# A change to a kernel

A Trainium2 kernel in Tile for eight cores. Each change is traced through the code before it is run; then its result is given, and at the end why.

## The inputs

From the reference program:

~~~python
kernel_name = 'mk_metaformer_d1_conv_nhwc256_r2_0e5ce5'
~~~

The reference program's inputs, by name, type and shape, before any split over the cores:

~~~text
x: bfloat16 [1, 192, 192, 128]
L0_conv_l_pair: bfloat16 [1, 192, 192, 128]
L0_conv_protein_pair: bfloat16 [1, 192, 192, 128]
L0_conv_inter_pair: bfloat16 [1, 192, 192, 128]
L0_conv_z_mask: bfloat16 [1, 192, 192]
L0_conv_ln_g: bfloat16 [128]
L0_conv_ln_b: bfloat16 [128]
L0_conv_lnc_g: bfloat16 [64]
L0_conv_lnc_b: bfloat16 [64]
L0_conv_Wg1: bfloat16 [128, 64]
L0_conv_bg1: bfloat16 [64]
L0_conv_Wg2: bfloat16 [128, 64]
L0_conv_bg2: bfloat16 [64]
L0_conv_Wg3: bfloat16 [128, 64]
L0_conv_bg3: bfloat16 [64]
L0_conv_W1: bfloat16 [128, 64]
L0_conv_b1: bfloat16 [64]
L0_conv_W2: bfloat16 [128, 64]
L0_conv_b2: bfloat16 [64]
L0_conv_W3: bfloat16 [128, 64]
L0_conv_b3: bfloat16 [64]
L0_conv_Wend: bfloat16 [128, 128]
L0_conv_bend: bfloat16 [128]
L0_conv_Wsum: bfloat16 [64, 128]
L0_conv_bsum: bfloat16 [128]
L0_ffn_Wr: bfloat16 [128, 8]
L0_ffn_br: bfloat16 [8]
L0_ffn_W1: bfloat16 [8, 128, 256]
L0_ffn_b1: bfloat16 [8, 256]
L0_ffn_W2: bfloat16 [8, 256, 128]
L0_ffn_b2: bfloat16 [8, 128]
L0_ffn_gamma: bfloat16 [128]
L0_ffn_beta: bfloat16 [128]
~~~

## The kernel

This version passes the check below. Parts that the changes do not touch are left out, as marked.

~~~python
import concourse.bass as bass
import concourse.tile as tile
from concourse import mybir
from concourse.libnrt import PhysicalAddress, logical_to_physical_core_id
from concourse.kernels.custom_comms.operand import get_peer_info
from concourse.masks import make_identity
A = mybir.ActivationFunctionType
ALU = mybir.AluOpType
AX = mybir.AxisListType
BF = mybir.dt.bfloat16
F32 = mybir.dt.float32
I32 = mybir.dt.int32
RG = [list(range(8))]
MAGIC = float(0x5F3759DF)
NTOK = 192 * 192
# ... lines 16 to 25 left out
def kernel(tc, ins, outs):
    nc = tc.nc
    V, S, P, T, SP = nc.vector, nc.scalar, nc.gpsimd, nc.tensor, nc.sync
# ... lines 29 to 33 left out
    ):
        wk = tc.sbuf_pool(name="work", bufs=2)
        wk_cm, wk = wk, wk.__enter__()
# ... lines 37 to 39 left out
            tile = staticmethod(lambda sh, dt, name, tag: smp.tile(sh, dt, name=name, tag=tag, bufs=2 if tag == "tr" else 1))
        class _St:
            tile = staticmethod(lambda sh, dt, name, tag: smp.tile(sh, dt, name=name, tag="st", bufs=1))
        trp, stp = _Tr, _St
        def mm(n=128, name="mm"):
            return mmp.tile([128, 2, 512], F32, name=name, tag="mm")
        ident = cst.tile([128, 128], BF, name="ident")
# ... lines 47 to 51 left out
        def load_row(v, u, nm):
            t = wk.tile([128, 2, 6, 128], BF, name=nm, tag="nat", bufs=4)
            SP.dma_start(
# ... lines 55 to 57 left out
        def load_col(v, u, nm, perm):
            t = wk.tile([96, 2, 8, 128], BF, name=nm, tag="nat", bufs=4)
            if perm:
                for hi in range(2):
                    SP.dma_start(out=t[:, hi], in_=v[:, 8 * u:8 * u + 8, :].rearrange(
                        "(a h b) k c -> h a b k c", h=2, b=4)[hi])
# ... lines 64 to 109 stand in the diff
        ind2 = cst.tile([128, 2], BF, name="ind2")
# ... lines 111 to 166 stand in the diff
            y = wk.tile([128, 64], F32, name="nwy", tag="nwy", bufs=2)[:, :n]
            t = wk.tile([128, 64], F32, name="nwt", tag="nwt", bufs=2)[:, :n]
            w = wk.tile([128, 64], F32, name="nww", tag="nww", bufs=2)[:, :n]
            return [
                lambda: S.activation(m2, m, A.Square),
                lambda: V.scalar_tensor_tensor(v, e2, eps, m2, ALU.add, ALU.subtract),
            ] + rsqrt_steps(v, y, t, w, dst, gain)
        def rsqrt_steps(v, y, t, w, dst, gain=1.0):
            return [
                lambda: V.tensor_scalar(t.bitcast(I32), v.bitcast(I32), 1, None, ALU.logical_shift_right),
                lambda: V.tensor_scalar(y.bitcast(I32), t.bitcast(I32), -1.0, MAGIC, ALU.mult, ALU.add),
                lambda: V.scalar_tensor_tensor(t, y, 1.0, y, ALU.mult, ALU.mult),
                lambda: V.tensor_tensor(t, t, v, ALU.mult),
                lambda: V.tensor_scalar(w, t, 0.375 * gain, -1.25 * gain, ALU.mult, ALU.add),
# ... lines 181 to 189 stand in the diff
                f()
        GX = (1.0 + 1e-5) ** -0.5
        EX = 1e-11 / (1.0 + 1e-5)
        def bcast(rs, h, name):
            bc = trp.tile([128, 768], BF, name=name, tag="bc")
            for a in range(6):
                T.transpose(bc[:, 128 * a:128 * a + 128], rs[:, h, a:a + 1].to_broadcast([128, 128]), ident[:])
            return bc
# ... lines 198 to 201 left out
        def gate(xs, gi, vi, dst):
            G = mm(name="G")
            W = mm(name="Vv")
            for j in range(2):
                for h in range(2):
                    c0 = 768 * h + 384 * j
                    T.matmul(G[64 * h:64 * h + 64, j, 0:384], wc[:, 64 * gi:64 * gi + 64], xs[:, c0:c0 + 384],
                             start=True, stop=True)
            for j in range(2):
                for h in range(2):
                    c0 = 768 * h + 384 * j
# ... lines 213 to 216 left out
            V.scalar_tensor_tensor(dst.rearrange("p (j n) -> p j n", j=2), W[:, :, 0:384], colb[:, vi:vi + 1],
                                   sg[:], ALU.add, ALU.mult)
            main_op()
        d_ab1 = big.tile([96, 2, 8, 192], BF, name="d_ab1", offset=0)
        d_ab2 = big.tile([96, 2, 8, 192], BF, name="d_ab2", offset=6144)
        d_pp = big.tile([96, 2, 8, 192], BF, name="d_pp", offset=12288)
        d_lp = big.tile([96, 2, 8, 192], BF, name="d_lp", offset=18432)
        recv = big.tile([128, 12, 192], BF, name="recv", offset=73728)
        ssum = big.tile([9, 8], F32, name="ssum", offset=96768)
        shared = [d_ab1, d_ab2, d_pp, d_lp, recv, ssum]
        with tc.collective(replica_groups=RG, shared_outs=[t[:] for t in shared], sems=7) as cc:
            sems = cc.sems
            xraw = big.tile([128, 6, 768], BF, name="xraw", offset=78336)
# ... lines 230 to 242 stand in the diff
            nats, raws, rss, xss, sts, items, later = {}, {}, {}, {}, {}, [], []
            def load(t, u):
                if t == 0:
                    return x_nat[u]
                if t == 3:
                    return load_row(ipv, u, f"ip_nat{u}")
                return load_col((lpv, ppv)[t - 1], u, f"nat{t}_{u}", t == 2)
            def stage_a(i):
                t, u, h = i // 6, i % 6 // 2, i % 2
# ... lines 252 to 270 stand in the diff
                if i >= 9 and i % 2:
                    P.tensor_tensor(sqs[i][:], raws[i], raws[i], ALU.mult)
                else:
                    V.tensor_tensor(sqs[i][:], raws[i], raws[i], ALU.mult)
                    main_op()
            def stage_st(i):
                t = i // 6
                if i % 6 == 0:
                    sts[t] = stp.tile([128, 36, 2], F32, name="st", tag="st")
                for a in range(6):
                    c = 6 * (i % 6) + a
                    T.matmul(sts[t][:, c, 0:1], raws[i][:, a * 128:(a + 1) * 128], inv[:], start=True, stop=True)
# ... lines 283 to 303 left out
            def send_units(dst, src, u, sem):
                n = 0
                for h in range(2):
                    n += cc.remote_dma_broadcast_einops(
                        dst[32 * u:32 * u + 32, h],
                        src[64 * h:64 * h + 64, u].rearrange("c (k n) -> c k n", k=4),
                        remote_sem=sem, rearrange="R (S c) k n -> S (R k) c n")
                return n
            tot = {1: 0, 2: 0, 0: 0}
            def g_ab1(u):
                ab1 = wk.tile([128, 768], BF, name="ab1", tag="ab1", bufs=2)
                gate(xss[0, u], 0, 1, ab1[:])
                def mask():
                    P.tensor_tensor(s_ab1[:, u], ab1[:], m_hc[:, u], ALU.mult)
                    tot[0] += send_units(d_ab1, s_ab1, u, sems[0])
                    if u == 2:
                        cc.wait_inc(sems[0], tot[0], acquire=[d_ab1[:]])
                later.append(mask)
            def g_ab2(u, hr):
# ... lines 323 to 339 left out
                def send():
# ... lines 341 to 346 left out
                    n = cc.remote_dma_broadcast_einops(d_ab2[:], s_ab2m[:], remote_sem=sems[1],
                                                       rearrange="R p h S f -> S p h R f")
                    cc.wait_inc(sems[1], n, acquire=[d_ab2[:]])
                if u == 2 and hr == 1:
                    later.append(send)
            def g_col(t, u):
                if u == 0:
                    s_g[t] = wk.tile([128, 3, 768], BF, name=f"s_c{t}", tag="s_gate", bufs=2)
                dst, sem = (d_lp, sems[3]) if t == 1 else (d_pp, sems[2])
                gate(xss[t, u], 0 if t == 1 else 2, 1 if t == 1 else 3, s_g[t][:, u])
                def send():
                    if t == 2:
                        tot[t] += send_units(dst, s_g[t], u, sem)
                    elif u == 2:
                        for h in range(2):
                            tot[t] += cc.remote_dma_broadcast_einops(
                                dst[:, h], s_g[t][64 * h:64 * h + 64].rearrange("c u (k n) -> c (u k) n", k=4),
                                remote_sem=sem, rearrange="R (S c) k n -> S (R k) c n")
                    if u == 2:
                        cc.wait_inc(sem, tot[t], acquire=[dst[:]])
# ... lines 367 to 371 left out
            def g_ip(u):
                gip = wk.tile([128, 768], BF, name="gip", tag="gip", bufs=2)
                gate(xss[3, u], 0, 1, gip[:])
                later.append(lambda: P.tensor_tensor(abip[:, u], abip[:, u], gip[:], ALU.mult))
            def g_e(b):
                E = mm(name="E")
                for j in range(2):
                    c0 = 768 * b + 384 * j
                    T.matmul(E[:, j, 0:384], wc[:, 384:512], xs_x[:, c0:c0 + 384], start=True, stop=True)
                S.activation(gm[:, b].rearrange("p (j n) -> p j n", j=2), E[:, :, 0:384], A.Sigmoid,
                             bias=colb[:, 6:7])
            def stage_c(t, u):
                if t == 0:
                    return [lambda: g_ab1(u), lambda: g_ab2(u, 0), lambda: g_ab2(u, 1)]
# ... lines 386 to 398 stand in the diff
                        f()
                    if items:
                        items.pop(0)()
                    elif idle and (0, 2) in xss and i > LAG + 8:
                        idle.pop(0)()
                    if 0 <= i - LAG < 24:
                        stage_b(i - LAG)
                    if i < 24:
                        stage_sq(i)
# ... lines 408 to 525 stand in the diff
                for a in range(6):
                    for h in range(2):
                        T.transpose(bc[64 * h:64 * h + 64, 128 * a:128 * a + 128],
# ... lines 529 to 571 stand in the diff
                    T.matmul(Xp[:, j, 0:384], ones[0:1, :], beta3[:].rearrange("o a b -> o (a b)"), start=True, stop=False)
                    for a in range(3):
                        q = 3 * j + a
                        T.matmul(Xp[:, j, 128 * a:128 * a + 128], x1[b][:].rearrange("p (t a) -> p a t", a=6)[:, q], ident[:],
                                 start=False, stop=a == 2)
                x1b[b] = wk.tile([128, 768], BF, name=f"x1b{b}", bufs=1)
                S.copy(x1b[b][:].rearrange("p (j n) -> p j n", j=2), Xp[:, :, 0:384])
            stot = cst.tile([9, 1], F32, name="stot")
            V.tensor_reduce(stot[:], ssum[:], AX.X, ALU.add)
            lg = stp.tile([128, 8], F32, name="lg", tag="st")
            T.matmul(lg[:], stot[:].to_broadcast([9, 128]), rmat[:], start=True, stop=True)
# ... lines 583 to 609 left out
            V.tensor_tensor(tw[:, 5:6], sm[:, 49:50], sm[:, 48:49], ALU.subtract)
            S.activation(tw[:, 6:7], tw[:, 5:6], A.Exp, scale=tw[:, 4:5])
            V.tensor_scalar(tw[:, 7:8], tw[:, 6:7], 1.0, None, ALU.add)
            V.reciprocal(tw[:, 2:3], tw[:, 7:8])
            V.tensor_tensor(tw[:, 3:4], tw[:, 6:7], tw[:, 2:3], ALU.mult)
# ... lines 615 to 618 left out
            for k, e in enumerate(es):
                V.tensor_copy(w1s[:, k], w1c[:].rearrange("p (e f) -> p e f", e=8)[:, bass.ds(e, 1), :].rearrange("p o f -> p (o f)"))
                V.tensor_copy(b1s[:, k], b1c[:].rearrange("p (e h) -> p e h", h=2)[:, bass.ds(e, 1), :].rearrange("p o f -> p (o f)"))
# ... lines 622 to 629 stand in the diff
            for k in range(2):
                V.tensor_scalar(wd2[:, k:k + 1], iot[:], idf[0:8, k:k + 1], tw[0:8, 2 + k:3 + k], ALU.is_equal, ALU.mult)
            wd = cst.tile([8, 1], BF, name="wd")
            V.tensor_tensor(wd[:], wd2[:, 0:1], wd2[:, 1:2], ALU.add)
# ... lines 634 to 669 left out
                v = wk.tile([128, 64], F32, name="nwv", tag="nwv", bufs=3)
# ... lines 671 to 682 left out
        with tc.collective(replica_groups=RG, shared_outs=[t[:] for t in alls], sems=6) as cc:
            gsem = cc.sems
            ov = out[:, :, :, :].rearrange("b (r v) s c -> (b r) (v s c)", v=24).rearrange(
                "r (w p n) -> w p r n", w=6, p=128)
            for arm in tc.SwitchCoreId([mybir.EngineType.Pool, mybir.EngineType.SP], n=128):
# ... lines 688 to 692 left out
                if r != 0:
                    dst = core(0)
                    mask = get_peer_info(arm.pa, dst).peer_dma_mask
                    for b in range(6):
                        cc.remote_dma(alls[b][:, r, :], ot[b][:], remote_sem=gsem[b], pid=dst.pnc,
                                      routing_id=dst.rid, dma_engine_mask=mask)
                else:
                    cc.wait_entry_barrier(synchronizes=[])
# ... lines 701 to 703 left out
                    for b in range(6):
                        cc.wait_inc(gsem[b], n, acquire=[alls[b][:]])
# ... lines 706 to 709 left out
~~~

## The check

Each version is built for the chip and then run in the instruction-level simulator with its race detector on. The run must end, and the outputs must be finite and agree with the reference within bounds. A version can fail by a data race, a semaphore race, a deadlock, NaN or inf, wrong values, a read of memory that it has not written, or a refusal by the build. The simulator fills memory that was never written with NaN and refuses most reads of bytes that still belong to an earlier tile. Tile gives a tile its slot at its first write; tiles of one tag take their slots in the order in which the code first writes them, while other ready work may be reordered; a deadlock over slots is found when the kernel is built.

## Change 1, to the kernel above

~~~diff
--- before.py
+++ after.py
@@ -64,46 +64,22 @@
                 return t
             SP.dma_start(out=t[:], in_=v[:, 8 * u:8 * u + 8, :].rearrange("(i p) k c -> p i k c", p=96))
             return t
+        ET = mybir.EngineType
         x_nat = [load_row(xv, u, f"x_nat{u}") for u in range(3)]
-        mrow = cst.tile([1, 24 * 192], BF, name="mrow")
-        SP.dma_start(out=mrow[:], in_=ins["L0_conv_z_mask"][:, :, :].rearrange("b r s -> b (r s)"))
-        mnat = cst.tile([24, 192], BF, name="mnat")
-        SP.dma_start(out=mnat[:], in_=ins["L0_conv_z_mask"][:, :, :].rearrange("b r s -> (b r) s"))
         wraw = big.tile([128, 512], BF, name="wraw", offset=53760)
         rows = cst.tile([1, 1408], BF, name="rows")
         offs = {}
         pos = 0
-        wnames = ["Wg1", "W1", "Wg2", "W2", "Wg3", "W3", "Wend"]
-        for n in wnames:
-            w = ins["L0_conv_" + n]
-            wd = w.shape[1]
-            S.dma_start(out=wraw[:, pos:pos + wd], in_=w[:, :])
-            pos += wd
-        pos = 0
-        for n in ["L0_conv_bg1", "L0_conv_b1", "L0_conv_bg2", "L0_conv_b2", "L0_conv_bg3", "L0_conv_b3",
-                  "L0_conv_bend", "L0_conv_ln_g", "L0_conv_ln_b", "L0_conv_lnc_g", "L0_conv_lnc_b",
-                  "L0_conv_bsum", "L0_ffn_gamma", "L0_ffn_beta", "L0_ffn_br"]:
-            b = ins[n]
-            wd = b.shape[0]
-            (P if "ln" in n or "bg" in n else S).dma_start(out=rows[:, pos:pos + wd], in_=b[:].unsqueeze(0))
+        for n in ["L0_conv_ln_g", "L0_conv_ln_b", "L0_conv_lnc_g", "L0_conv_lnc_b", "L0_conv_bg1", "L0_conv_b1",
+                  "L0_conv_bg2", "L0_conv_b2", "L0_conv_bg3", "L0_conv_b3", "L0_conv_bend", "L0_conv_bsum"]:
+            wd = ins[n].shape[0]
+            P.dma_start(out=rows[:, pos:pos + wd], in_=ins[n][:].unsqueeze(0))
             offs[n] = (pos, wd)
             pos += wd
         def row(n):
             o, w = offs[n]
             return rows[:, o:o + w]
-        m_hc = big.tile([128, 3, 768], BF, name="m_hc", offset=49152)
-        for h in range(2):
-            SP.dma_start(
-                out=m_hc[64 * h:64 * h + 64],
-                in_=ins["L0_conv_z_mask"][:, :, :].rearrange(
-                    "b (u h k) s -> h b u (k s)", u=3, h=2)[h].to_broadcast([64, 3, 768]))
-        wsraw = cst.tile([64, 128], BF, name="wsraw")
-        S.dma_start(out=wsraw[:], in_=ins["L0_conv_Wsum"][:, :])
-        cmat = cst.tile([128, 128], BF, name="cmat")
-        V.tensor_scalar(cmat[:], ident[:], 1.0 / 128, None, ALU.subtract)
-        cmat64 = cst.tile([64, 64], BF, name="cmat64")
-        V.tensor_scalar(cmat64[:], ident[0:64, 0:64], 1.0 / 64, None, ALU.subtract)
-        ones = cst.tile([8, 128], BF, name="ones")
+        ones = cst.tile([128, 128], BF, name="ones")
         V.memset(ones[:], 1.0)
         inv = cst.tile([128, 1], BF, name="inv")
         V.memset(inv[:], 1.0 / 128)
@@ -111,56 +87,88 @@
         V.memset(ind2[:], 0.0)
         V.memset(ind2[0:64, 0:1], 1.0 / 64)
         V.memset(ind2[64:128, 1:2], 1.0 / 64)
-        pc = stp.tile([128, 512], F32, name="pc", tag="st")
-        for j, n in enumerate(["L0_conv_ln_g", "L0_conv_ln_b"]):
-            T.matmul(pc[:, j:j + 1], row(n), ones[0:1, 0:1], start=True, stop=True)
-        for j, n in enumerate(["L0_conv_lnc_g", "L0_conv_lnc_b"]):
-            T.matmul(pc[0:64, 2 + j:3 + j], row(n), ones[0:1, 0:1], start=True, stop=True)
+        warm = cst.tile([128, 8], F32, name="warm")
+        S.activation(warm[:, 0:1], inv[:], A.Sigmoid)
+        cmat = cst.tile([128, 128], BF, name="cmat")
+        V.tensor_scalar(cmat[:], ident[:], 1.0 / 128, None, ALU.subtract)
+        cmat64 = cst.tile([64, 64], BF, name="cmat64")
+        V.tensor_scalar(cmat64[:], ident[0:64, 0:64], 1.0 / 64, None, ALU.subtract)
+        pwm = trp.tile([128, 1024], BF, name="pwm", tag="tr")
+        for k in range(16):
+            T.transpose(pwm[:, 128 * (k % 8):128 * (k % 8) + 128], ident[:], ident[:])
+        pos = 0
+        for n in ["Wg1", "W1", "Wg2", "W2", "Wg3", "W3", "Wend"]:
+            w = ins["L0_conv_" + n]
+            wd = w.shape[1]
+            S.dma_start(out=wraw[:, pos:pos + wd], in_=w[:, :])
+            pos += wd
+        mnat = cst.tile([24, 192], BF, name="mnat")
+        SP.dma_start(out=mnat[:], in_=ins["L0_conv_z_mask"][:, :, :].rearrange("b r s -> (b r) s"))
+        wsraw = cst.tile([64, 128], BF, name="wsraw")
+        SP.dma_start(out=wsraw[:], in_=ins["L0_conv_Wsum"][:, :])
+        m_hc = big.tile([128, 3, 768], BF, name="m_hc", offset=49152)
+        for h in range(2):
+            SP.dma_start(
+                out=m_hc[64 * h:64 * h + 64],
+                in_=ins["L0_conv_z_mask"][:, :, :].rearrange(
+                    "b (u h k) s -> h b u (k s)", u=3, h=2)[h].to_broadcast([64, 3, 768]))
         lncol = cst.tile([128, 4], F32, name="lncol")
-        V.tensor_copy(lncol[:, 0:2], pc[:, 0:2])
-        V.tensor_copy(lncol[0:64, 2:4], pc[0:64, 2:4])
         lnb = cst.tile([128, 2], BF, name="lnb")
-        V.tensor_copy(lnb[:, 0:1], pc[:, 1:2])
-        V.tensor_copy(lnb[0:64, 1:2], pc[0:64, 3:4])
         wscl = big.tile([128, 512], BF, name="wscl", offset=54784)
-        V.tensor_scalar(wscl[:], wraw[:], lncol[:, 0:1], None, ALU.mult)
-        pw = mm(name="pw")
-        T.matmul(pw[:, 0, :], cmat[:], wscl[:], start=True, stop=True)
         wc = cst.tile([128, 512], BF, name="wc")
-        S.copy(wc[:], pw[:, 0, :])
-        pb = stp.tile([128, 512], F32, name="pb", tag="st")
-        bn = ["L0_conv_bg1", "L0_conv_b1", "L0_conv_bg2", "L0_conv_b2", "L0_conv_bg3", "L0_conv_b3"]
-        for j, n in enumerate(bn):
+        colb = cst.tile([128, 8], F32, name="colb")
+        row2 = big.tile([1, 4, 128], BF, name="row2", offset=55808)
+        wss = cst.tile([64, 128], BF, name="wss")
+        wsc = cst.tile([128, 128], BF, name="wsc")
+        bsrow = cst.tile([1, 128], BF, name="bsrow")
+        mask2 = cst.tile([96, 2, 24], BF, name="mask2")
+        def prep_a():
+            pc = mm(name="pc")[:, 0, :]
+            for j, n in enumerate(["L0_conv_ln_g", "L0_conv_ln_b"]):
+                T.matmul(pc[:, j:j + 1], row(n), ones[0:1, 0:1], start=True, stop=True)
+            for j, n in enumerate(["L0_conv_lnc_g", "L0_conv_lnc_b"]):
+                T.matmul(pc[0:64, 2 + j:3 + j], row(n), ones[0:1, 0:1], start=True, stop=True)
+            V.tensor_copy(lncol[:, 0:2], pc[:, 0:2])
+            V.tensor_copy(lncol[0:64, 2:4], pc[0:64, 2:4])
+            V.tensor_copy(lnb[:, 0:1], pc[:, 1:2])
+            V.tensor_copy(lnb[0:64, 1:2], pc[0:64, 3:4])
+            V.tensor_scalar(wscl[:], wraw[:], lncol[:, 0:1], None, ALU.mult)
+            V.tensor_scalar(wss[:], wsraw[:], lncol[0:64, 2:3], None, ALU.mult)
+        def prep_b():
+            pw = mm(name="pw")
+            T.matmul(pw[:, 0, :], cmat[:], wscl[:], start=True, stop=True)
             for h in range(2):
-                o = pb[64 * h:64 * h + 64, j:j + 1]
-                T.matmul(o, wraw[:, 64 * j:64 * j + 64], lnb[:, 0:1], start=True, stop=False)
-                T.matmul(o, row(n), ones[0:1, 0:1], start=False, stop=True)
-        T.matmul(pb[:, 6:7], wraw[:, 384:512], lnb[:, 0:1], start=True, stop=False)
-        T.matmul(pb[:, 6:7], row("L0_conv_bend"), ones[0:1, 0:1], start=False, stop=True)
-        T.matmul(pb[:, 7:8], wsraw[:], lnb[0:64, 1:2], start=True, stop=False)
-        T.matmul(pb[:, 7:8], row("L0_conv_bsum"), ones[0:1, 0:1], start=False, stop=True)
-        colb = cst.tile([128, 8], F32, name="colb")
-        V.tensor_copy(colb[:], pb[:, 0:8])
-        pr = stp.tile([128, 512], F32, name="pr", tag="st")
-        o2 = offs["L0_conv_bg2"][0]
-        T.matmul(pr[0:1, 0:128], lnb[:, 0:1], wraw[:, 128:256], start=True, stop=False)
-        T.matmul(pr[0:1, 0:128], ones[0:1, 0:1], rows[:, o2:o2 + 128], start=False, stop=True)
-        row2 = big.tile([1, 4, 128], BF, name="row2", offset=55808)
-        for j in range(4):
-            V.tensor_copy(row2[:, j, :], pr[0:1, 0:128])
-        wss = cst.tile([64, 128], BF, name="wss")
-        V.tensor_scalar(wss[:], wsraw[:], lncol[0:64, 2:3], None, ALU.mult)
-        pws = stp.tile([128, 512], F32, name="pws", tag="st")
-        for h in range(2):
-            T.matmul(pws[64 * h:64 * h + 64, 0:128], cmat64[:], wss[:], start=True, stop=True)
-        wsc = cst.tile([128, 128], BF, name="wsc")
-        V.tensor_copy(wsc[:], pws[:, 0:128])
-        def var_of(m, e2, n, pt, eps):
-            m2 = wk.tile([128, 64], F32, name="nwm2", tag="nwm2", bufs=2)
-            S.activation(m2[:pt, :n], m, A.Square)
-            v = wk.tile([128, 64], F32, name="nwv", tag="nwv", bufs=3)
-            V.scalar_tensor_tensor(v[:pt, :n], e2, eps, m2[:pt, :n], ALU.add, ALU.subtract)
-            return v
+                T.matmul(pw[64 * h:64 * h + 64, 1, 0:128], cmat64[:], wss[:], start=True, stop=True)
+            V.tensor_copy(wc[:], pw[:, 0, :])
+            V.tensor_copy(wsc[:], pw[:, 1, 0:128])
+        def prep_c():
+            pm = mm(name="pb")
+            pb = pm[:, 0, :]
+            bn = ["L0_conv_bg1", "L0_conv_b1", "L0_conv_bg2", "L0_conv_b2", "L0_conv_bg3", "L0_conv_b3"]
+            for j, n in enumerate(bn):
+                for h in range(2):
+                    o = pb[64 * h:64 * h + 64, j:j + 1]
+                    T.matmul(o, wraw[:, 64 * j:64 * j + 64], lnb[:, 0:1], start=True, stop=False)
+                    T.matmul(o, row(n), ones[0:1, 0:1], start=False, stop=True)
+            T.matmul(pb[:, 6:7], wraw[:, 384:512], lnb[:, 0:1], start=True, stop=False)
+            T.matmul(pb[:, 6:7], row("L0_conv_bend"), ones[0:1, 0:1], start=False, stop=True)
+            pr = pm[:, 1, :]
+            o2 = offs["L0_conv_bg2"][0]
+            T.matmul(pr[0:1, 0:128], lnb[:, 0:1], wraw[:, 128:256], start=True, stop=False)
+            T.matmul(pr[0:1, 0:128], ones[0:1, 0:1], rows[:, o2:o2 + 128], start=False, stop=True)
+            o2 = offs["L0_conv_bsum"][0]
+            T.matmul(pr[0:1, 128:256], lnb[0:64, 1:2], wsraw[:], start=True, stop=False)
+            T.matmul(pr[0:1, 128:256], ones[0:1, 0:1], rows[:, o2:o2 + 128], start=False, stop=True)
+            V.tensor_copy(colb[:, 0:7], pb[:, 0:7])
+            V.tensor_copy(row2[:], pr[0:1, 0:128].unsqueeze(1).to_broadcast([1, 4, 128]))
+            V.tensor_copy(bsrow[:], pr[0:1, 128:256])
+        def prep_d():
+            pm = mm(name="pm")[:, 0, :]
+            mv = mnat[:].rearrange("r (m h) -> r h m", h=2)
+            for h in range(2):
+                T.matmul(pm[0:96, h * 24:h * 24 + 24], mv[:, h],
+                         ident[0:24, 0:24].rearrange("p (u h k) -> p h u k", u=3, h=2), start=True, stop=True)
+            V.tensor_copy(mask2[:], pm[0:96, 0:48].rearrange("p (h r) -> p h r", h=2))
         def newton_steps(m, e2, n, dst, eps, gain=1.0):
             m2 = wk.tile([128, 64], F32, name="nwm2", tag="nwm2", bufs=2)[:, :n]
             v = wk.tile([128, 64], F32, name="nwv", tag="nwv", bufs=3)[:, :n]
@@ -181,9 +189,14 @@
                 lambda: V.tensor_tensor(w, w, t, ALU.mult),
                 lambda: V.scalar_tensor_tensor(dst, w, 1.875 * gain, y, ALU.add, ALU.mult),
             ]
-        def newton(m, e2, n, pt, dst, eps, gain=1.0):
-            for f in newton_steps(m, e2, n, dst, eps, gain):
-                f()
+        def rstd_act(m, e2, n, dst, eps):
+            m2 = wk.tile([128, 64], F32, name="nwm2", tag="nwm2", bufs=2)[:, :n]
+            v = wk.tile([128, 64], F32, name="nwv", tag="nwv", bufs=3)[:, :n]
+            S.activation(m2, m, A.Square)
+            V.scalar_tensor_tensor(v, e2, eps, m2, ALU.add, ALU.subtract)
+            S.activation(m2, v, A.Sqrt)
+            with nc.allow_low_precision(reason="the factor is used in bf16"):
+                V.reciprocal(dst, m2)
         def rsqrt_of(v, n, pt, dst, gain=1.0):
             y, t, w = [wk.tile([128, 64], F32, name=k, tag=k, bufs=2)[:, :n] for k in ("nwy", "nwt", "nww")]
             for f in rsqrt_steps(v[:, :n], y, t, w, dst, gain):
@@ -230,13 +243,6 @@
             xs_x = big.tile([128, 24 * 192], BF, name="xs_x", offset=58368)
             s_ab1 = wk.tile([128, 3, 768], BF, name="s_ab1", tag="s_gate", bufs=2)
             s_ab2 = big.tile([96, 2, 8, 8, 24], BF, name="s_ab2", offset=24576)
-            pm = stp.tile([128, 512], F32, name="pm", tag="st")
-            mv = mnat[:].rearrange("r (m h) -> r h m", h=2)
-            for h in range(2):
-                T.matmul(pm[0:96, h * 24:h * 24 + 24], mv[:, h],
-                         ident[0:24, 0:24].rearrange("p (u h k) -> p h u k", u=3, h=2), start=True, stop=True)
-            mask2 = cst.tile([96, 2, 24], BF, name="mask2")
-            V.tensor_copy(mask2[:], pm[0:96, 0:48].rearrange("p (h r) -> p h r", h=2))
             abip = big.tile([128, 3, 768], BF, name="abip", offset=67584)
             gm = big.tile([128, 6, 768], BF, name="gm", offset=87552)
             s_g = {"ab1": s_ab1}
@@ -252,19 +258,21 @@
                 if h == 0:
                     nats[t, u] = load(t, u)
                 nat = nats[t, u]
-                tr = trp.tile([128, 768], BF, name="tr", tag="tr")
+                tr = trp.tile([128, 1024], BF, name="tr", tag="tr")
                 if t in (0, 3):
                     tiles, pt = [nat[:, h, a] for a in range(6)], 128
                 else:
                     tiles, pt = [nat[:, i2, 4 * h + k if t == 2 else 2 * k + h] for k in range(4) for i2 in range(2)], 96
                 for a, tl in enumerate(tiles):
                     T.transpose(tr[:, a * pt:(a + 1) * pt], tl, ident[:pt, :pt])
+                if i < LAG:
+                    T.transpose(tr[:, 768:896], ident[:], ident[:])
                 raw = xraw[:, 2 * u + h] if t == 0 else wk.tile([128, 768], BF, name="rawc", tag="rawc", bufs=12)[:]
                 raws[i] = raw
                 if pt == 128:
-                    S.copy(raw.rearrange("p (t a) -> p t a", a=6), tr[:].rearrange("p (a t) -> p t a", a=6))
+                    S.copy(raw.rearrange("p (t a) -> p t a", a=6), tr[:, 0:768].rearrange("p (a t) -> p t a", a=6))
                 else:
-                    S.copy(raw, tr[:])
+                    S.copy(raw, tr[:, 0:768])
             sqs = {}
             def stage_sq(i):
                 sqs[i] = wk.tile([128, 768], BF, name="sq", tag="sq", bufs=4)
@@ -386,13 +394,116 @@
                 if t == 3:
                     return [lambda: g_ip(u)]
                 return [lambda: g_col(t, u)]
+            def ffn_prep():
+                V.memset(wr_raw[:, 8:9], 1.0 / 128)
+                neg = cst.tile([128, 9], BF, name="neg")
+                V.memset(neg[:], 0.0)
+                V.memset(neg[:, 8:9], -1.0)
+                P.iota(tie[:], pattern=[[1, 8]], base=0, channel_multiplier=0, allow_small_or_imprecise_dtypes=True)
+                P.iota(iot[:], pattern=[[0, 1]], base=0, channel_multiplier=1, allow_small_or_imprecise_dtypes=True)
+                V.tensor_scalar(tie[:], tie[:], 2.0 ** -26, None, ALU.mult)
+                w2mean = cst.tile([128, 16], F32, name="w2mean")
+                V.tensor_reduce(w2mean[:], w2raw[:].rearrange("p e h d -> p (e h) d"), AX.X, ALU.add)
+                V.tensor_scalar(w2mean[:], w2mean[:], 1.0 / 128, None, ALU.mult)
+                P.tensor_tensor(w2c[:], w2raw[:].rearrange("p e h d -> p (e h) d"),
+                                w2mean[:].unsqueeze(2).to_broadcast([128, 16, 128]), ALU.subtract)
+                for q in range(2):
+                    pq = mm(name="pq")
+                    for j in range(2):
+                        T.matmul(pq[:, j, :], cmat[:],
+                                 w1raw[:].rearrange("p e f -> p (e f)")[:, 1024 * q + 512 * j:1024 * q + 512 * j + 512],
+                                 start=True, stop=True)
+                    S.copy(w1c[:, 1024 * q:1024 * q + 1024].rearrange("p (j n) -> p j n", j=2), pq[:])
+                b2m = cst.tile([8, 1], F32, name="b2m")
+                V.tensor_reduce(b2m[:], b2raw[:], AX.X, ALU.add)
+                V.tensor_scalar(b2m[:], b2m[:], 1.0 / 128, None, ALU.mult)
+                for j in range(3):
+                    V.tensor_scalar(b2c[:, j], b2raw[:], b2m[:, 0:1], None, ALU.subtract)
+                pw1 = stp.tile([128, 512], F32, name="pw1", tag="st")
+                T.matmul(pw1[:, 0:16], b1raw[:], ident[0:16, 0:16], start=True, stop=True)
+                T.matmul(pw1[0:9, 16:24], neg[:], wr_raw[:, 0:8], start=True, stop=False)
+                T.matmul(pw1[0:9, 16:24], ident[0:8, 0:9], ident[0:8, 0:8], start=False, stop=True)
+                T.matmul(pw1[:, 128:256], ones[0:1, :], rows2[:, 0:128], start=True, stop=True)
+                T.matmul(pw1[:, 256:264], ones[0:1, :], rows2[:, 256:264], start=True, stop=True)
+                for b in range(6):
+                    for a in range(6):
+                        T.matmul(pw1[:, 300 + 6 * b + a:301 + 6 * b + a],
+                                 mrow[:, 768 * b + 128 * a:768 * b + 128 * a + 128], ones[0:1, 0:1], start=True, stop=True)
+                V.tensor_copy(b1c[:], pw1[:, 0:16])
+                V.tensor_scalar(rmat[:], pw1[0:9, 16:24], 1.0 / NTOK, None, ALU.mult)
+                V.tensor_copy(gammaB[:], pw1[:, 128:256])
+                V.tensor_copy(brB[:], pw1[:, 256:264])
+                V.tensor_copy(mtok[:].rearrange("p b a -> p (b a)"), pw1[:, 300:336])
+                V.tensor_copy(beta3[:], rows2[:, 128:256].unsqueeze(1).to_broadcast([1, 3, 128]))
+            w1raw = w2raw = None
+            def ffn_loads():
+                nonlocal w1raw, w2raw
+                w1raw = big.tile([128, 8, 256], BF, name="w1raw", offset=24576)
+                SP.dma_start(out=w1raw[:], in_=ins["L0_ffn_W1"][:, :, :].rearrange("e d f -> d e f"))
+                w2raw = big.tile([128, 8, 2, 128], BF, name="w2raw", offset=28672)
+                SP.dma_start(out=w2raw[:], in_=ins["L0_ffn_W2"][:, :, :].rearrange("e (h f) d -> f e h d", h=2))
+            b1raw = cst.tile([16, 128], BF, name="b1raw")
+            SP.dma_start(out=b1raw[:], in_=ins["L0_ffn_b1"][:, :].rearrange("e (h f) -> (e h) f", h=2))
+            b2raw = cst.tile([8, 128], BF, name="b2raw")
+            SP.dma_start(out=b2raw[:], in_=ins["L0_ffn_b2"][:, :])
+            wr_raw = cst.tile([128, 9], BF, name="wr_raw")
+            SP.dma_start(out=wr_raw[:, 0:8], in_=ins["L0_ffn_Wr"][:, :])
+            rows2 = cst.tile([1, 264], BF, name="rows2")
+            SP.dma_start(out=rows2[:, 0:128], in_=ins["L0_ffn_gamma"][:].unsqueeze(0))
+            SP.dma_start(out=rows2[:, 128:256], in_=ins["L0_ffn_beta"][:].unsqueeze(0))
+            SP.dma_start(out=rows2[:, 256:264], in_=ins["L0_ffn_br"][:].unsqueeze(0))
+            mrow = cst.tile([1, 24 * 192], BF, name="mrow")
+            SP.dma_start(out=mrow[:], in_=ins["L0_conv_z_mask"][:, :, :].rearrange("b r s -> b (r s)"))
+            w1c = big.tile([128, 8 * 256], BF, name="w1c", offset=105472)
+            w2c = big.tile([128, 16, 128], BF, name="w2c", offset=109568)
+            tie = cst.tile([128, 8], F32, name="tie")
+            iot = cst.tile([8, 1], F32, name="iot")
+            b2c = cst.tile([8, 3, 128], BF, name="b2c")
+            b1c = cst.tile([128, 16], F32, name="b1c")
+            rmat = cst.tile([9, 8], F32, name="rmat")
+            gammaB = cst.tile([128, 128], BF, name="gammaB")
+            brB = cst.tile([128, 8], F32, name="brB")
+            beta3 = cst.tile([1, 3, 128], BF, name="beta3")
+            mtok = cst.tile([128, 6, 6], BF, name="mtok")
+            e_ab2 = big.tile([96, 2, 16, 96], BF, name="e_ab2", offset=36864)
+            blk = big.tile([96, 2, 8, 192], BF, name="blk", offset=43008)
+            def einsum():
+                for hi in range(2):
+                    for cg in range(2):
+                        B = mm(name="B")
+                        for cq in range(4):
+                            c = 4 * cg + cq
+                            o = B[0:96, cq // 2, (cq % 2) * 192:(cq % 2) * 192 + 192]
+                            for hk in range(2):
+                                T.matmul(o, e_ab2[:, hk, 2 * c + hi], d_lp[:, hk, c], start=hk == 0, stop=False)
+                            for hk in range(2):
+                                T.matmul(o, d_pp[:, hk, c, 96 * hi:96 * hi + 96], d_ab1[:, hk, c],
+                                         start=False, stop=hk == 1)
+                        dst = blk[:, hi, 4 * cg:4 * cg + 4].rearrange("p (j c) n -> p j (c n)", j=2)
+                        if cg == 0:
+                            S.copy(dst, B[0:96, :, 0:384])
+                        else:
+                            V.tensor_copy(dst, B[0:96, :, 0:384])
+                    n = cc.remote_dma_broadcast_einops(recv[64 * hi:64 * hi + 64], blk[:, hi], remote_sem=sems[4 + hi],
+                                                       rearrange="R (S i) c j -> S (R c) i j")
+                for hi in range(2):
+                    cc.wait_inc(sems[4 + hi], n, acquire=[recv[64 * hi:64 * hi + 64]])
+            def region_rest():
+                for h in range(2):
+                    P.tensor_copy(e_ab2[:, h].rearrange("p f (q m) -> p f q m", q=8),
+                                  d_ab2[:, h].rearrange("p q (f m) -> p f q m", f=16))
+                ffn_prep()
+                einsum()
+                S.activation(warm[:, 1:2], warm[:, 0:1], A.Sqrt)
             idle = [lambda u=u: g_ab3(u) for u in range(3)] + [lambda b=b: g_e(b) for b in range(6)]
             LAG = 11
-            ET = mybir.EngineType
+            prep = {3: prep_a, 5: prep_b, 7: prep_c, 9: prep_d, 26: ffn_loads}
             with tc.manual_schedule(engines={ET.PE, ET.Activation, ET.DVE, ET.Pool}):
                 i = 0
                 while i < 24 + LAG or items or idle or later or queue:
                     now, later = later, []
+                    if i in prep:
+                        prep[i]()
                     if i < 24:
                         stage_a(i)
                     for f in now:
@@ -408,118 +519,29 @@
                     if 0 <= i - 2 < 24:
                         stage_st(i - 2)
                     i += 1
-            e_ab2 = big.tile([96, 2, 16, 96], BF, name="e_ab2", offset=36864)
-            for h in range(2):
-                P.tensor_copy(e_ab2[:, h].rearrange("p f (q m) -> p f q m", q=8),
-                              d_ab2[:, h].rearrange("p q (f m) -> p f q m", f=16))
-            blk = big.tile([96, 2, 8, 192], BF, name="blk", offset=43008)
-            for hi in range(2):
-                for cg in range(2):
-                    B = mm(name="B")
-                    for cq in range(4):
-                        c = 4 * cg + cq
-                        o = B[0:96, cq // 2, (cq % 2) * 192:(cq % 2) * 192 + 192]
-                        first = True
-                        for hk in range(2):
-                            l1 = d_pp[:, hk, c, 96 * hi:96 * hi + 96]
-                            T.matmul(o, l1, d_ab1[:, hk, c], start=first, stop=False)
-                            first = False
-                        for hk in range(2):
-                            l2 = e_ab2[:, hk, 2 * c + hi]
-                            T.matmul(o, l2, d_lp[:, hk, c], start=False, stop=hk == 1)
-                    if cg == 0:
-                        S.copy(blk[:, hi, 4 * cg:4 * cg + 4].rearrange("p (j c) n -> p j (c n)", j=2),
-                               B[0:96, :, 0:384])
-                    else:
-                        V.tensor_copy(blk[:, hi, 4 * cg:4 * cg + 4].rearrange("p (j c) n -> p j (c n)", j=2),
-                                      B[0:96, :, 0:384])
-                n = cc.remote_dma_broadcast_einops(recv[64 * hi:64 * hi + 64], blk[:, hi], remote_sem=sems[4 + hi],
-                                                   rearrange="R (S i) c j -> S (R c) i j")
-            for hi in range(2):
-                cc.wait_inc(sems[4 + hi], n, acquire=[recv[:]])
-            pmt = stp.tile([128, 512], F32, name="pmt", tag="st")
-            for b in range(6):
-                for a in range(6):
-                    T.matmul(pmt[:, 6 * b + a:6 * b + a + 1], mrow[:, 768 * b + 128 * a:768 * b + 128 * a + 128],
-                             ones[0:1, 0:1], start=True, stop=True)
-            mtok = cst.tile([128, 6, 6], BF, name="mtok")
-            V.tensor_copy(mtok[:].rearrange("p b a -> p (b a)"), pmt[:, 0:36])
-            w1raw = big.tile([128, 8, 256], BF, name="w1raw", offset=97280)
-            SP.dma_start(out=w1raw[:], in_=ins["L0_ffn_W1"][:, :, :].rearrange("e d f -> d e f"))
-            w2raw = big.tile([128, 8, 2, 128], BF, name="w2raw", offset=101376)
-            SP.dma_start(out=w2raw[:], in_=ins["L0_ffn_W2"][:, :, :].rearrange("e (h f) d -> f e h d", h=2))
-            b1raw = cst.tile([16, 128], BF, name="b1raw")
-            SP.dma_start(out=b1raw[:], in_=ins["L0_ffn_b1"][:, :].rearrange("e (h f) -> (e h) f", h=2))
-            b2raw = cst.tile([8, 128], BF, name="b2raw")
-            SP.dma_start(out=b2raw[:], in_=ins["L0_ffn_b2"][:, :])
-            wr_raw = cst.tile([128, 9], BF, name="wr_raw")
-            SP.dma_start(out=wr_raw[:, 0:8], in_=ins["L0_ffn_Wr"][:, :])
-            V.memset(wr_raw[:, 8:9], 1.0 / 128)
-            neg = cst.tile([128, 9], BF, name="neg")
-            V.memset(neg[:], 0.0)
-            V.memset(neg[:, 8:9], -1.0)
-            tie = cst.tile([128, 8], F32, name="tie")
-            P.iota(tie[:], pattern=[[1, 8]], base=0, channel_multiplier=0, allow_small_or_imprecise_dtypes=True)
-            V.tensor_scalar(tie[:], tie[:], 2.0 ** -26, None, ALU.mult)
-            w1c = big.tile([128, 8 * 256], BF, name="w1c", offset=105472)
-            for q in range(2):
-                pq = mm(name="pq")
-                for j in range(2):
-                    T.matmul(pq[:, j, :], cmat[:], w1raw[:].rearrange("p e f -> p (e f)")[:, 1024 * q + 512 * j:1024 * q + 512 * j + 512],
-                             start=True, stop=True)
-                S.copy(w1c[:, 1024 * q:1024 * q + 1024].rearrange("p (j n) -> p j n", j=2), pq[:])
-            w2mean = cst.tile([128, 16], F32, name="w2mean")
-            V.tensor_reduce(w2mean[:], w2raw[:].rearrange("p e h d -> p (e h) d"), AX.X, ALU.add)
-            V.tensor_scalar(w2mean[:], w2mean[:], 1.0 / 128, None, ALU.mult)
-            w2c = big.tile([128, 16, 128], BF, name="w2c", offset=109568)
-            P.tensor_tensor(w2c[:], w2raw[:].rearrange("p e h d -> p (e h) d"),
-                            w2mean[:].unsqueeze(2).to_broadcast([128, 16, 128]), ALU.subtract)
-            b2m = cst.tile([8, 1], F32, name="b2m")
-            V.tensor_reduce(b2m[:], b2raw[:], AX.X, ALU.add)
-            V.tensor_scalar(b2m[:], b2m[:], 1.0 / 128, None, ALU.mult)
-            b2c = cst.tile([8, 3, 128], BF, name="b2c")
-            for j in range(3):
-                V.tensor_scalar(b2c[:, j], b2raw[:], b2m[:, 0:1], None, ALU.subtract)
-            pw1 = stp.tile([128, 512], F32, name="pw1", tag="st")
-            T.matmul(pw1[:, 0:16], b1raw[:], ident[0:16, 0:16], start=True, stop=True)
-            T.matmul(pw1[0:9, 16:24], neg[:], wr_raw[:, 0:8], start=True, stop=False)
-            T.matmul(pw1[0:9, 16:24], ident[0:8, 0:9], ident[0:8, 0:8], start=False, stop=True)
-            T.matmul(pw1[:, 128:256], ones[0:1, :], row("L0_ffn_gamma"), start=True, stop=True)
-            T.matmul(pw1[:, 256:264], ones[0:1, :], row("L0_ffn_br"), start=True, stop=True)
-            b1c = cst.tile([128, 16], F32, name="b1c")
-            V.tensor_copy(b1c[:], pw1[:, 0:16])
-            rmat = cst.tile([9, 8], F32, name="rmat")
-            V.tensor_scalar(rmat[:], pw1[0:9, 16:24], 1.0 / NTOK, None, ALU.mult)
-            gammaB = cst.tile([128, 128], BF, name="gammaB")
-            V.tensor_copy(gammaB[:], pw1[:, 128:256])
-            brB = cst.tile([128, 8], F32, name="brB")
-            V.tensor_copy(brB[:], pw1[:, 256:264])
-            beta3 = cst.tile([1, 3, 128], BF, name="beta3")
-            for j in range(3):
-                V.tensor_copy(beta3[:, j], row("L0_ffn_beta"))
+                region_rest()
             wk_cm.__exit__(None, None, None)
             wk_cm = tc.sbuf_pool(name="work2", bufs=2, reuse_waits="tile")
             wk = wk_cm.__enter__()
-            pbr = stp.tile([128, 512], F32, name="pbr", tag="st")
-            o2 = offs["L0_conv_bsum"][0]
-            T.matmul(pbr[0:1, 0:128], lnb[0:64, 1:2], wsraw[:], start=True, stop=False)
-            T.matmul(pbr[0:1, 0:128], ones[0:1, 0:1], rows[:, o2:o2 + 128], start=False, stop=True)
-            bsrow = cst.tile([1, 128], BF, name="bsrow")
-            V.tensor_copy(bsrow[:], pbr[0:1, 0:128])
             x1, xs1, x1b = [None] * 6, [None] * 6, [None] * 6
-            lgt = stp.tile([128, 512], F32, name="lgt", tag="lgt")
-            for u in range(3):
+            lgt = stp.tile([128, 512], F32, name="lgt", tag="st")
+            tl = {}
+            def t_stat(u):
                 Bs = wk.tile([128, 768], BF, name="Bs", tag="Bs", bufs=3)
-                V.tensor_tensor(Bs[:], recv[:, 4 * u:4 * u + 4].rearrange("p i j -> p (i j)"), abip[:, u], ALU.add)
+                (V if u == 0 else P).tensor_tensor(
+                    Bs[:], recv[:, 4 * u:4 * u + 4].rearrange("p i j -> p (i j)"), abip[:, u], ALU.add)
                 Bq = wk.tile([128, 768], BF, name="Bq", tag="sq", bufs=3)
                 S.activation(Bq[:], Bs[:], A.Square)
                 st = trp.tile([128, 2, 6, 2], F32, name="stb", tag="tr")
                 for a in range(6):
                     T.matmul(st[:, 0, a, :], Bs[:, 128 * a:128 * a + 128], ind2[:], start=True, stop=True)
                     T.matmul(st[:, 1, a, :], Bq[:, 128 * a:128 * a + 128], ind2[:], start=True, stop=True)
+                tl[u] = Bs, st
+            def t_norm(u):
+                Bs, st = tl[u]
                 rb = wk.tile([128, 6, 2], F32, name="rb", tag="rb", bufs=2)
-                newton(st[:, 0].rearrange("p a h -> p (a h)"), st[:, 1].rearrange("p a h -> p (a h)"), 12, 128,
-                       rb[:].rearrange("p a h -> p (a h)"), 1e-5)
+                rstd_act(st[:, 0].rearrange("p a h -> p (a h)"), st[:, 1].rearrange("p a h -> p (a h)"), 12,
+                         rb[:].rearrange("p a h -> p (a h)"), 1e-5)
                 rbm = wk.tile([128, 6, 2], BF, name="rbm", tag="rbm", bufs=2)
                 V.tensor_tensor(rbm[:], rb[:], mtok[:, 2 * u:2 * u + 2].rearrange("p h a -> p a h"), ALU.mult)
                 bc = trp.tile([128, 768], BF, name="bcb", tag="bc")
@@ -529,43 +551,72 @@
                                     rbm[:, a, h:h + 1].to_broadcast([128, 64]), ident[:])
                 Bn = wk.tile([128, 768], BF, name="Bn", tag="Bn", bufs=2)
                 V.tensor_tensor(Bn[:], Bs[:], bc[:], ALU.mult)
-                st2 = trp.tile([128, 2, 6, 2], F32, name="st2", tag="tr")
+                tl[u] = Bn
+            def t_res(u, h):
+                b = 2 * u + h
+                hs = slice(64 * h, 64 * h + 64)
+                Bn = tl[u]
+                P2 = mm(name="P2")
+                for j in range(2):
+                    c0 = 768 * b + 384 * j
+                    T.matmul(P2[:, j, 0:384], wsc[hs], Bn[hs, 384 * j:384 * j + 384], start=True, stop=False)
+                    T.matmul(P2[:, j, 0:384], bsrow[:], mrow[:, c0:c0 + 384], start=False, stop=True)
+                tmp = wk.tile([128, 768], BF, name="tmp", tag="tmp", bufs=3)
+                if h == 0:
+                    t1 = wk.tile([128, 768], BF, name="t1", tag="t1", bufs=2)
+                    S.copy(t1[:].rearrange("p (j n) -> p j n", j=2), P2[:, :, 0:384])
+                    V.tensor_tensor(tmp[:], t1[:], gm[:, b], ALU.mult)
+                else:
+                    V.tensor_tensor(tmp[:].rearrange("p (j n) -> p j n", j=2), P2[:, :, 0:384],
+                                    gm[:, b].rearrange("p (j n) -> p j n", j=2), ALU.mult)
+                x1[b] = wk.tile([128, 768], BF, name=f"x1_{b}", bufs=1)
+                V.tensor_tensor(x1[b][:], tmp[:], xraw[:, b], ALU.add)
+                sq1 = wk.tile([128, 768], BF, name="sq1", tag="sq", bufs=3)
+                S.activation(sq1[:], x1[b][:], A.Square)
+                tl[u, h] = sq1
+            def t_st2(u):
+                st2 = trp.tile([128, 12, 2], F32, name="st2", tag="tr")
                 for h in range(2):
                     b = 2 * u + h
-                    hs = slice(64 * h, 64 * h + 64)
-                    P2 = mm(name="P2")
-                    for j in range(2):
-                        c0 = 768 * b + 384 * j
-                        T.matmul(P2[:, j, 0:384], wsc[hs], Bn[hs, 384 * j:384 * j + 384], start=True, stop=False)
-                        T.matmul(P2[:, j, 0:384], bsrow[:], mrow[:, c0:c0 + 384], start=False, stop=True)
-                    t1 = wk.tile([128, 768], BF, name="t1", tag="t1", bufs=3)
-                    S.copy(t1[:].rearrange("p (j n) -> p j n", j=2), P2[:, :, 0:384])
-                    tmp = wk.tile([128, 768], BF, name="tmp", tag="tmp", bufs=2)
-                    V.tensor_tensor(tmp[:], t1[:], gm[:, b], ALU.mult)
-                    x1[b] = wk.tile([128, 768], BF, name=f"x1_{b}", bufs=1)
-                    V.tensor_tensor(x1[b][:], tmp[:], xraw[:, b], ALU.add)
-                    sq1 = wk.tile([128, 768], BF, name="sq1", tag="sq", bufs=3)
-                    S.activation(sq1[:], x1[b][:], A.Square)
                     for a in range(6):
-                        T.matmul(st2[:, h, a, 0:1], x1[b][:, 128 * a:128 * a + 128], inv[:], start=True, stop=True)
-                        T.matmul(st2[:, h, a, 1:2], sq1[:, 128 * a:128 * a + 128], inv[:], start=True, stop=True)
+                        T.matmul(st2[:, 6 * h + a, 0:1], x1[b][:, 128 * a:128 * a + 128], inv[:], start=True, stop=True)
+                        T.matmul(st2[:, 6 * h + a, 1:2], tl[u, h][:, 128 * a:128 * a + 128], inv[:], start=True, stop=True)
                 r1 = wk.tile([128, 2, 6], BF, name="r1", tag="rs", bufs=3)
-                newton(st2[:].rearrange("p h a s -> p (h a) s")[:, :, 0], st2[:].rearrange("p h a s -> p (h a) s")[:, :, 1], 12, 128,
-                       r1[:].rearrange("p h a -> p (h a)"), 1e-5)
+                rstd_act(st2[:, :, 0], st2[:, :, 1], 12, r1[:].rearrange("p h a -> p (h a)"), 1e-5)
+                tl["r", u] = r1
+            def t_xs(u):
                 for h in range(2):
                     b = 2 * u + h
-                    bc1 = bcast(r1, h, "bc1")
+                    bc1 = bcast(tl["r", u], h, "bc1")
                     xs1[b] = wk.tile([128, 768], BF, name=f"xs1_{b}", bufs=1)
                     V.tensor_tensor(xs1[b][:], x1[b][:], bc1[:], ALU.mult)
                     for j in range(2):
                         T.matmul(lgt[0:9, 0:384], wr_raw[:], xs1[b][:, 384 * j:384 * j + 384],
                                  start=b == 0 and j == 0, stop=b == 5 and j == 1)
+            with tc.manual_schedule(engines={ET.PE, ET.Activation, ET.DVE, ET.Pool}):
+                t_stat(0)
+                t_stat(1)
+                t_norm(0)
+                t_res(0, 0)
+                t_res(0, 1)
+                t_stat(2)
+                t_norm(1)
+                t_st2(0)
+                t_res(1, 0)
+                t_res(1, 1)
+                t_xs(0)
+                t_norm(2)
+                t_st2(1)
+                t_res(2, 0)
+                t_res(2, 1)
+                t_xs(1)
+                t_st2(2)
+                t_xs(2)
             lsum = cst.tile([9, 1], F32, name="lsum")
             V.tensor_reduce(lsum[:], lgt[0:9, 0:384], AX.X, ALU.add)
             n = cc.remote_dma_broadcast_einops(ssum[:], lsum[:], remote_sem=sems[6], repeat="R p c -> S p (R c)")
             cc.wait_inc(sems[6], n, acquire=[ssum[:]])
-            warm = cst.tile([9, 1], F32, name="warm")
-            S.activation(warm[:], lsum[:], A.Exp, scale=0.0)
+            S.activation(warm[0:9, 2:3], lsum[:], A.Exp, scale=0.0)
             for b in range(6):
                 Xp = mm(name="Xp")
                 for j in range(2):
@@ -622,8 +673,6 @@
             for k, e in enumerate(es):
                 V.tensor_scalar(w2s[:, k], w2c[:].rearrange("p (e h) d -> p e (h d)", h=2)[:, bass.ds(e, 1), :].rearrange("p o f -> p (o f)"),
                                 tw[:, 2 + k:3 + k], None, ALU.mult)
-            iot = cst.tile([8, 1], F32, name="iot")
-            P.iota(iot[:], pattern=[[0, 1]], base=0, channel_multiplier=1, allow_small_or_imprecise_dtypes=True)
             idf = cst.tile([128, 2], F32, name="idf")
             V.tensor_copy(idf[:], idx[:, 0:2])
             wd2 = cst.tile([8, 2], F32, name="wd2")
~~~

### Trace

1. Hunks in order.
 - Setup: `ET` moves up. `rows` now holds twelve vectors. `ones` grows to 128 partitions. `warm` and `pwm` (tag "tr") are new, and DMA issue engines change.
 - `prep_a` to `prep_d`: the weight preparation moves into functions using "mm" PSUM tiles instead of "st". `colb` column 7 is no longer written. `bsrow` and `mask2` are made here.
 - `var_of` and `newton` go; `rstd_act` comes.
 - The `pm`/`mask2` block is removed from the collective.
 - `stage_a`: `tr` becomes 1024 wide, with an extra transpose.
 - `ffn_prep`, `ffn_loads`, `einsum`, `region_rest`: moved work. `w1raw`/`w2raw` go to offsets 24576/28672, and `rows2` is new.
 - Loop: `prep[i]()` at 3, 5, 7, 9 and 26, with `region_rest()` at the end.
 - Tail: split into `t_stat`, `t_norm`, `t_res`, `t_st2`, `t_xs` under a second manual schedule. `warm` is reused.
 - `iot` moves to `ffn_prep`.

2. Rows. Widths are ln_g and ln_b 128 each, lnc 64 each, six of 64, bend 128, bsum 128: 256+128+384+256 = 1024 of 1408. Does `rows[:, o2:o2 + 128]` from bg2 still cover bg2 and b2? The list has "L0_conv_bg2", "L0_conv_b2" adjacent, so yes. gamma, beta and br are no longer in `offs`; their printed readers now use `rows2[:, 0:128]`, `[:, 128:256]` and `[:, 256:264]`, each loaded by its own DMA.

3. `pwm` and `tr`. 1024 bf16 are 2048 bytes, one bank exactly. Sixteen transposes write columns 0 to 1023 twice, on TensorE alone, and nobody reads them. The Trainium skill states that matmuls complete in program order, so the repeated writes are ordered. In `stage_a`, `tr[:, 768:896]` stays inside the bank and the copies read only `tr[:, 0:768]`. A 1- or 2-byte transpose clears bank bits but never accumulates, and these tiles hold no open group.

4. `prep_a` at i=3. TensorE writes `pc[:, 0:2]` and `pc[0:64, 2:4]`; DVE copies exactly those into `lncol` and `lnb`. `wscl` and `wss` follow, from DMA'd `wraw` and `wsraw`. `lnb[64:128, 1]` stays unwritten; printed reads use `lnb[0:64, 1:2]`.

5. `prep_b` at i=5. Bank 0 of `pw` gets 512 columns; bank 1 gets columns 0:128 in both partition halves. Both are copied whole, to `wc` and `wsc`. No unwritten partition is read.

6. `prep_c` at i=7. Are two groups ever open in one bank? Each `start=True, stop=False` is followed at once by its `start=False, stop=True`, on the same output. The bank-1 groups at columns 0:128 and 128:256 run one after the other; the second start clears bits only after the first has finished. `colb[:, 0:7]` covers the printed reads (vi of 1 and 3, and 6:7). Column 7 has no printed reader. `row2` is [1, 4, 128], filled by a broadcast read of [1, 1, 128]: shapes agree. `bsrow` reads 128:256, the columns bsum wrote.

7. `prep_d` at i=9: `mask2` from `pm[0:96, 0:48]`, two matmuls of 24 columns. The first gate needs `xss`, made by `stage_b`, whose first index comes at i=11. So `wc`, `colb` and `mask2` precede their printed consumers in code order, and "mm" tiles of the preps are each read within the same function. No slot stays held.

8. `ffn_loads` at i=26. `w1raw` is 8*256*2 = 4096 bytes at 24576..28672; `w2raw` ends at 32768. `s_ab2` is 2*8*8*24*2 = 6144 bytes at 24576..30720. Does any code after i=26 still use `s_ab2`? `stage_b` for t=0, u=2, h=1 has i-LAG=5, so i=16. The t=0 units give three items each, nine in all, and one is popped per trip. Unit 0 can start around i=12 or 13, so the ninth pop is about i=21, and `later` runs the send one trip on, about i=22. The queue's exact delay is in lines left out, as is the place of `s_ab2m`. The margin is about four trips, and an overlapping write behind earlier readers is a dependency Tile orders. No printed line places a later use of `s_ab2`.

9. Python scope. `w1raw` is bound to None in the kernel before `ffn_loads` rebinds it through `nonlocal`; `ffn_prep` runs after the loop, which reaches i=26 since it lasts at least to 35. `tl` inside `stage_a` is a local loop name and does not touch the outer dictionary. No printed call to `newton` or `var_of` remains; the left-out lines cannot be checked.

10. `ffn_prep`. `pw1` takes the single "st" slot after the last `sts` reads. Its one accumulating pair, columns 16:24, closes before the next start. Columns 300:336 fit in 512. Every copied region (0:16, [0:9] 16:24, 128:256, 256:264, 300:336) was written. Pool touches only SBUF: iota and `w2c`.

11. `einsum`. The sum order is swapped: `e_ab2`×`d_lp` starts, `d_pp`×`d_ab1` stops at hk=1, four terms as before. Each group finishes before the next one starts in its bank. Waits `sems[4 + hi]` now acquire `recv[64 * hi:64 * hi + 64]`, which is what that semaphore's sends write; `Bs` reads all 128 partitions, and both halves were acquired. Each semaphore still gets one send set and one wait of n, so no increment moves to another wait. Pool's `e_ab2` copy waits for `d_ab2`, whose send is in the loop ahead of it on every core, so no cycle between cores forms.

12. `rstd_act`. The Square of m goes to `m2`; v = e2+eps-m2 has one PSUM input, `e2`, and one SBUF input. Sqrt overwrites `m2` after v is made; Tile tracks that dependency. Can v be negative, giving NaN? Squares are rounded to bf16, but channel variance of these sums is far above that error, and a zero token gives eps. The bf16 `r1` output sits under `allow_low_precision`. Sqrt error is far below bf16.

13. Tail slots, "tr" with two buffers: st0 in A, st1 in B. `t_norm(0)` frees A before `t_stat(2)`; `t_norm(1)` frees B before `t_st2(0)`, which reads its tile itself. `t_norm(2)` frees A before `t_st2(1)`. No wait points forward.

14. "sq" with three: Bq0, Bq1, sq(0,0) fill it. sq(0,1) takes Bq0's slot and Bq2 takes Bq1's, both read already. `t_st2(0)` frees two before `t_res(1, 0)`; `t_st2(1)` comes before `t_res(2, 0)`. At most three are live. Bs has three, Bn at most one to two live, and "bc" is read before the next write. No deadlock over slots.

15. `lgt` takes "st" (the wrapper forces that tag) after `pw1`. Its group spans `t_xs(0)` to `t_xs(2)`, with start only at b=0, j=0. Could another start clear its bits? No other "st" tile is written between, and other tiles have other banks, so the sum survives. `lg` follows after `lsum` reads it.

16. Engines and space. `t_res` with h=1 reads `P2` from PSUM and `gm` from SBUF on DVE: one PSUM input, legal. Pool's `Bs` add uses SBUF only. New bytes are small (`rows2` 528, `warm` 32), while the old `w1raw`/`w2raw` range is vacated.

17. Weighing. The riskiest access is the load of `w1raw`/`w2raw` over the old send buffers at i=26. The printed pop rate puts the last use near i=22, closed by `prep = {..., 26: ffn_loads}` coming later. The remaining doubt is in left-out lines. No certain fault was found, so the forecast is a pass.

Verdict before the run: it passes the check (chance of passing: 77 in 100).

### Result

The version passed the check.

## Why change 1 passed

A near version deadlocked:

~~~text
concourse.bass_interp.DeadlockException: Deadlock detected!
Tile s_ab2_201 (needed by I-711, InstTensorTensor from kernel.py::343) is waiting for a slot of tag 'offset=24576 bytes=6144 bufs=1 align_bytes=32' of pool 'big' (bufs=1); live tiles on the bytes of that tag's free slots: w1raw_204, w2raw_206.
Tile bc_768 (needed by I-769, InstMatmult from kernel.py::209) is waiting for a slot of tag 'bc' (without tag= or offset=, a tile's tag is its name) of pool 'small' (bufs=1); all of that tag's slots are held by bc_715.
If the tiles on a line above must be live at the same time, raise bufs= for their tag or give some of them another tag.
[cut]
~~~

From that version to this one:

~~~diff
--- before.py
+++ after.py
@@ -436,8 +436,11 @@
                 V.tensor_copy(mtok[:].rearrange("p b a -> p (b a)"), pw1[:, 300:336])
                 V.tensor_copy(beta3[:], rows2[:, 128:256].unsqueeze(1).to_broadcast([1, 3, 128]))
-            w1raw = big.tile([128, 8, 256], BF, name="w1raw", offset=24576)
-            SP.dma_start(out=w1raw[:], in_=ins["L0_ffn_W1"][:, :, :].rearrange("e d f -> d e f"))
-            w2raw = big.tile([128, 8, 2, 128], BF, name="w2raw", offset=28672)
-            SP.dma_start(out=w2raw[:], in_=ins["L0_ffn_W2"][:, :, :].rearrange("e (h f) d -> f e h d", h=2))
+            w1raw = w2raw = None
+            def ffn_loads():
+                nonlocal w1raw, w2raw
+                w1raw = big.tile([128, 8, 256], BF, name="w1raw", offset=24576)
+                SP.dma_start(out=w1raw[:], in_=ins["L0_ffn_W1"][:, :, :].rearrange("e d f -> d e f"))
+                w2raw = big.tile([128, 8, 2, 128], BF, name="w2raw", offset=28672)
+                SP.dma_start(out=w2raw[:], in_=ins["L0_ffn_W2"][:, :, :].rearrange("e (h f) d -> f e h d", h=2))
             b1raw = cst.tile([16, 128], BF, name="b1raw")
             SP.dma_start(out=b1raw[:], in_=ins["L0_ffn_b1"][:, :].rearrange("e (h f) -> (e h) f", h=2))
@@ -495,5 +498,5 @@
             idle = [lambda u=u: g_ab3(u) for u in range(3)] + [lambda b=b: g_e(b) for b in range(6)]
             LAG = 11
-            prep = {3: prep_a, 5: prep_b, 7: prep_c, 9: prep_d}
+            prep = {3: prep_a, 5: prep_b, 7: prep_c, 9: prep_d, 26: ffn_loads}
             with tc.manual_schedule(engines={ET.PE, ET.Activation, ET.DVE, ET.Pool}):
                 i = 0
~~~

The riskiest spot is the reuse of bytes 24576 to 32768. `s_ab2` occupies 6144 bytes from offset 24576; `w1raw` and `w2raw`, 4096 bytes each at 24576 and 28672, both overlap it. Tile gives a tile its slot at its first write. The message's tag for `s_ab2` carries its offset and size, so these tiles are not of one tag; it is the shared bytes that make one wait for another.

In the near version the two weight loads were written ahead of the loop, so they held those bytes. Their readers stand in `ffn_prep`, called from `region_rest()` after the loop. `s_ab2` is first written inside the loop, so the message has `s_ab2_201` waiting with `w1raw_204, w2raw_206` live. On the engines named in `manual_schedule` the releasing reads are written after the blocked write, and the deadlock shows that they did not move ahead of it. The second line, `bc_768` behind `bc_715`, is likely a consequence of that stop.

Here `ffn_loads` wraps the same lines, and `26: ffn_loads` calls it after the ab2 work. The nine t=0 items are popped, one a trip, from about i=12 or 13, so `s_ab2` takes the bytes first, which the pass bears out. The loads then wait for its release, and `ffn_prep` reads them later. The slot rule comes from the check's text; the holders come from the message.

On a chip. No chip run of this version is shown, and a pass in the simulator leaves that open.

The trace in hindsight. The forecast was right. Step 8 decided it, naming the three tiles, their bytes and the trip at which the loads are written. Its pop count rests partly on left-out lines, the queue and the place of `s_ab2m`; the result settles that doubt for the simulator. Step 13, "`t_norm(1)` frees B before `t_st2(0)`, which reads its tile itself. `t_norm(2)` frees A before `t_st2(1)`", holds: the tile of `t_stat(2)` takes A, and that of `t_st2(0)` takes B. Step 14, "sq(0,1) takes Bq0's slot and Bq2 takes Bq1's", holds. Step 9 left open unprinted callers of the removed functions; the pass settles that for the simulator.

To carry over. When a load into a fixed offset is moved ahead of a manually ordered loop, check which tile on the same bytes is first written inside that loop, and whether the load's readers come only after it.
